# A change to a kernel

A Trainium2 kernel in raw Bass. Each change is traced through the code before it is run; then its result is given, and at the end why.

## The kernel

This version passes the check below. Parts that the changes do not touch are left out, as marked.

~~~python
from contextlib import ExitStack
import numpy as np
import concourse.bass as bass
from concourse import mybir
ALU = mybir.AluOpType
ACT = mybir.ActivationFunctionType
AX = mybir.AxisListType
F32 = mybir.dt.float32
BF16 = mybir.dt.bfloat16
B, L, D = 2, 2048, 512
T = B * L
P = 128
KD = D // P
LC = 77
N0 = 16
CH = 8
G = D // CH
TAU = 16
NJ = L // TAU
CW = B * NJ
GB = 4
SQ = 10
LV = 7
class Scope:
    def __init__(self, nc, ctx, stage):
        self.nc, self.ctx, self.stage, self.sems, self.free = nc, ctx, stage, [], {}
        ctx.callback(self.close)
    def start(self):
        for sem in self.sems:
            self.nc.gpsimd.sem_inc(sem, 1 + self.free.get(sem.name, 0))
        self.nc.all_engine_barrier()
    def close(self):
        if self.sems:
            self.nc.clear_and_free_semaphores(self.sems)
            self.nc.all_engine_barrier()
    def sb(self, name, shape, dt=F32):
        return self.ctx.enter_context(self.nc.sbuf_tensor(f"{self.stage}_{name}", shape, dt))
    def ps(self, name, shape, dt=F32):
        return self.ctx.enter_context(self.nc.psum_tensor(f"{self.stage}_{name}", shape, dt))
    def sem(self, name, free=0):
        self.sems.append(self.nc.alloc_semaphore(name=f"{self.stage}_{name}"))
# ... lines 42 to 245 stand in the diff
        s = Scope(nc, ctx, "ssm")
        msk, idn = s.sb("msk", [P, P]), s.sb("idn", [P, P])
        U = s.sb("U", [P, 2, GB, CW])
        tpk = s.sb("tpk", [P, G, 16])
        bd = s.sb("bd", [P, 2, 2, GB, P])
        tb = s.sb("tb", [P, 2, GB, P])
        ob = s.sb("ob", [P, 2, GB, P])
        rg = s.sb("rg", [P, 2, GB, P])
        S = s.sb("S", [P, 2, GB, CW])
        Y = s.sb("Y", [P, 2, GB, CW])
        psa = s.ps("psa", [P, 2, GB, CW])
        psb = s.ps("psb", [P, 2, GB, CW])
        cst, toep = s.sem("cst"), s.sem("toep")
        loaded, stored, bdr, tob, trd, rgd, vmm, sev, kmm, kad, ymm, yev = [
            [s.sem(f"{n}{u}") for u in range(2)] for n in
            ("loaded", "stored", "bdr", "tob", "trd", "rgd", "vmm", "sev", "kmm", "kad", "ymm", "yev")]
        s.start()
        block = ctx.enter_context(nc.Block())
        xv = xgp.rearrange("(h g c) t j -> h g (c t) j", g=GB, c=CH)
        yv = ygp.rearrange("(h g c) t j -> h g (c t) j", g=GB, c=CH)
        LD = GB
        @block.sync
        def _(sp):
            sp.dma_start(msk[:], mask).then_inc(cst, 16)
            sp.dma_start(idn[:], ident).then_inc(cst, 16)
            for t in range(TAU):
                sp.dma_start(tpk[t:P:TAU],
                             hp_d[:, TAU - t:2 * TAU - t].rearrange("(g c) k -> c g k", c=CH)).then_inc(toep, 16)
            with sp.Fori(0, HB // 2) as i:
                for u in range(2):
                    hb = i * 2 + u
                    sp.wait_ge(ymm[u], 1 + i)
                    for g in range(GB):
                        sp.dma_start(U[:, u, g], xv[bass.ds(hb, 1), g].rearrange("a p j -> (a p) j")).then_inc(loaded[u], 16)
        @block.scalar
        def _(act):
            with act.Fori(0, HB // 2) as i:
                for u in range(2):
                    act.wait_ge(trd[u], 1 + i + 1)
                    nc.scalar.copy(rg[:, u], psa[:, u, :, 0:P]).then_inc(rgd[u], 1)
                for u in range(2):
                    act.wait_ge(vmm[u], 1 + i + 1)
                    nc.scalar.copy(S[:, u], psa[:, u]).then_inc(sev[u], 1)
                for u in range(2):
                    act.wait_ge(ymm[u], 1 + i + 1)
                    act.wait_ge(stored[u], 1 + i * (16 * GB))
                    nc.scalar.copy(Y[:, u], psa[:, u]).then_inc(yev[u], 1)
                    act.wait_ge(yev[u], 1 + i + 1)
                    for g in range(GB):
                        act.dma_start(yv[bass.ds(i * 2 + u, 1), g].rearrange("a p j -> (a p) j"), Y[:, u, g]).then_inc(stored[u], 16)
            for u in range(2):
                act.wait_ge(stored[u], 1 + HB // 2 * 16 * GB)
        @block.gpsimd
        def _(pool):
            pool.wait_ge(cst, 33)
            with pool.Fori(0, HB // 2) as i:
                for u in range(2):
                    pool.wait_ge(kmm[u], 1 + i * LV)
                    expand(nc.gpsimd, bd[:, u, 1], keep["bk"][:, bass.ds((i * 2 + u) * GB, GB)], msk[:]).then_inc(bdr[u], 1)
                    expand(nc.gpsimd, bd[:, u, 0], keep["pw"][:, 0, bass.ds((i * 2 + u) * GB, GB)], msk[:]).then_inc(bdr[u], 1)
                for l in range(1, LV):
                    for u in range(2):
                        if l == 1:
                            pool.wait_ge(trd[u], 1 + i + 1)
                        else:
                            pool.wait_ge(kmm[u], 1 + i * LV + l - 1)
                        expand(nc.gpsimd, bd[:, u, l % 2], keep["pw"][:, l, bass.ds((i * 2 + u) * GB, GB)], msk[:]).then_inc(bdr[u], 1)
        @block.vector
        def _(dve):
            dve.wait_ge(cst, 33)
            dve.wait_ge(toep, 1 + 16 * TAU)
            with dve.Fori(0, HB // 2) as i:
                for u in range(2):
                    dve.wait_ge(ymm[u], 1 + i)
                    expand(nc.vector, tb[:, u], tpk[:, bass.ds((i * 2 + u) * GB, GB)], msk[:]).then_inc(tob[u], 1)
                    expand(nc.vector, ob[:, u], keep["ck"][:, bass.ds((i * 2 + u) * GB, GB)], msk[:]).then_inc(tob[u], 1)
                for l in range(LV):
                    for u in range(2):
# ... lines 324 to 326 left out
                        dve.wait_ge(kmm[u], 1 + i * LV + l + 1)
                        if l:
                            dve.wait_ge(kad[u], 1 + i * LV + l)
                        sv = S[:, u].rearrange("p g (b j) -> p g b j", b=B)[:, :, :, sh:]
                        kv = psb[:, u].rearrange("p g (b j) -> p g b j", b=B)[:, :, :, sh:]
                        nc.vector.tensor_tensor(sv, sv, kv, ALU.add).then_inc(kad[u], 1)
        @block.tensor
        def _(pe):
            pe.wait_ge(cst, 33)
            with pe.Fori(0, HB // 2) as i:
                for u in range(2):
                    pe.wait_ge(bdr[u], 1 + i * (LV + 1) + 1)
# ... lines 339 to 348 left out
                for l in range(LV):
                    for u in range(2):
                        sh = 1 << l
                        pe.wait_ge(bdr[u], 1 + i * (LV + 1) + l + 2)
                        if l == 0:
                            pe.wait_ge(sev[u], 1 + i + 1)
                        pe.wait_ge(kad[u], 1 + i * LV + l)
# ... lines 356 to 360 left out
                for u in range(2):
                    pe.wait_ge(tob[u], 1 + i * 2 + 2)
                    pe.wait_ge(kad[u], 1 + i * LV + LV)
# ... lines 364 to 369 left out
def context_stage(nc, ctx_t, w, rows, keep, ident):
    with ExitStack() as ctx:
# ... lines 372 to 381 left out
        ps = s.ps("ps", [P, 8, 512])
        ld, ones, mm, ev = s.sem("ld"), s.sem("ones"), s.sem("mm"), s.sem("ev")
        s.start()
        block = ctx.enter_context(nc.Block())
        @block.sync
        def _(sp):
            sp.dma_start(cx[:], ctx_t.rearrange("(k p) n -> p k n", p=P)).then_inc(ld, 16)
            for n in names:
                sp.dma_start(W[n][:], w[n].rearrange("(k p) e -> p k e", p=P)).then_inc(ld, 16)
            for t, n in ((bv0, "bv0"), (bk1, "bk1"), (bq0, "bq0"), (bv1, "bv1")):
                sp.dma_start(t[:], w[n]).then_inc(ld, 16)
        @block.gpsimd
        def _(pool):
            nc.gpsimd.memset(one[:], 1.0).then_inc(ones, 1)
        @block.tensor
        def _(pe):
            pe.wait_ge(ld, 1 + 16 * (1 + len(names) + 4))
            pe.wait_ge(ones, 2)
            for a, (wn, src) in enumerate((("wk0_t", cx), ("wv0_t", cx), ("wk1", cx))):
                for e in range(KD):
                    if a == 2:
                        pe.wait_ge(ev, 2)
                    for k in range(KD):
                        last = nc.tensor.matmul(ps[:, (a % 2) * 4 + e, 0:NC], W[wn][:, k, e * P:(e + 1) * P], src[:, k], start=(k == 0), stop=(k == KD - 1))
                last.then_inc(mm, 1)
            pe.wait_ge(ev, 3)
# ... lines 408 to 414 left out
            last.then_inc(mm, 1)
            pe.wait_ge(ev, 4)
# ... lines 417 to 419 left out
            last.then_inc(mm, 1)
            pe.wait_ge(ev, 5)
            for e in range(KD):
                last = nc.tensor.matmul(ps[0:1, 4, 0:NC], bq0[:, e:e + 1], kp[:, e], start=(e == 0), stop=(e == KD - 1))
            last.then_inc(mm, 1)
        @block.scalar
        def _(act):
            act.wait_ge(mm, 2)
            nc.scalar.copy(kp[:], ps[:, 0:4, 0:NC]).then_inc(ev, 1)
            act.wait_ge(mm, 3)
            for e in range(KD):
                last = nc.scalar.activation(vp[:, e], ps[:, 4 + e, 0:NC], ACT.Identity, bias=bv0[:, e:e + 1])
            last.then_inc(ev, 1)
            act.wait_ge(mm, 4)
            for e in range(KD):
                last = nc.scalar.activation(keep["k1"][:, e], ps[:, e, 0:NC], ACT.Identity, bias=bk1[:, e:e + 1])
            last.then_inc(ev, 1)
            act.wait_ge(mm, 5)
            nc.scalar.copy(keep["v1"][:], ps[0:LC, 4:6])
            nc.scalar.copy(keep["vo0"][0:LC], ps[0:LC, 6:8]).then_inc(ev, 1)
            act.wait_ge(mm, 6)
            nc.scalar.copy(keep["m0"][:], ps[:, 0:4, 0:NC])
            act.wait_ge(mm, 7)
            nc.scalar.copy(keep["c0"][:], ps[0:1, 4, 0:NC]).then_inc(ev, 1)
# ... lines 444 to 452 left out
        self.stats, self.seen, self.aggr, self.root, self.rstd = [
            s.sem(f"{name}_{n}") for n in ("stats", "seen", "aggr", "root", "rstd")]
# ... lines 455 to 467 left out
def attn0_stage(nc, ygp, x_d, gamma, beta, bo, ident, keep, x2_d, amax_d):
    SC = float(D) ** -0.5
    with ExitStack() as ctx:
        s = Scope(nc, ctx, "at0")
        idn = s.sb("idn", [P, P])
# ... lines 473 to 483 left out
        r2, x2 = s.sb("r2", [P, NU, D]), s.sb("x2", [P, NU, D])
# ... lines 485 to 489 left out
        na, nb, nd = Norms(s, "na"), Norms(s, "nb"), Norms(s, "nd")
# ... lines 491 to 494 left out
        block = ctx.enter_context(nc.Block())
# ... lines 496 to 525 left out
                sp.sem_inc(q["seen"])
# ... lines 527 to 529 left out
                sp.sem_inc(q["seen"])
# ... lines 531 to 535 left out
                    sp.sem_inc(q["seen"])
# ... lines 537 to 550 left out
        def _(pool):
            nc.gpsimd.memset(one[:], 1.0).then_inc(q["set"], 1)
            nc.gpsimd.memset(eps[:], EPS).then_inc(q["set"], 1)
            nc.gpsimd.memset(pt[:], 1.0).then_inc(q["set"], 1)
            pool.wait_ge(q["cst"], 1 + 16 * 5)
            with pool.Fori(0, NB) as i:
                for u in range(NU):
                    pool.wait_ge(q["aok"], 1 + i * NU + u + 1)
                    nc.gpsimd.tensor_tensor(a[:, u], a[:, u], gm[:], ALU.mult).then_inc(q["agm"], 1)
                    pool.wait_ge(q["agm"], 1 + i * NU + u + 1)
                    nc.gpsimd.tensor_tensor(a[:, u], a[:, u], bt[:], ALU.add).then_inc(q["abt"], 1)
# ... lines 562 to 717 left out
TB = 512
def weights_stage(nc, w_up, w_gate, w_down, ident, upT, gateT, downT):
    with ExitStack() as ctx:
        s = Scope(nc, ctx, "wq")
        idn = s.sb("idn", [P, P])
# ... lines 723 to 725 left out
        ps = s.ps("ps", [P, 4, 512])
        ld = [s.sem("ld0"), s.sem("ld1")]
        idl, mx, sk, iv, t1, t2, t3, tr, ev = [s.sem(n) for n in ("idl", "mx", "sk", "iv", "t1", "t2", "t3", "tr", "ev")]
        tiles = [(w_up, upT, j) for j in range(4)] + [(w_gate, gateT, j) for j in range(4)] + [(w_down, downT, j) for j in range(4)]
        s.start()
        block = ctx.enter_context(nc.Block())
        @block.sync
        def _(sp):
            sp.dma_start(idn[:], ident).then_inc(idl, 16)
            for n, (src, _, j) in enumerate(tiles):
                if n >= NB:
                    sp.wait_ge(tr, 1 + 12 * (n - NB + 1))
                if n < 8:
                    sp.dma_start(w[:, n % NB].rearrange("p (r d) -> p r d", r=3), src.rearrange("(j r p) d -> j p r d", r=3, p=P)[j]).then_inc(ld[n % NB], 16)
                else:
                    sp.dma_start(w[:, n % NB], src[j * P:(j + 1) * P]).then_inc(ld[n % NB], 16)
        @block.vector
        def _(dve):
            for n in range(len(tiles)):
                b = n % NB
                wb = w[:, b].rearrange("p (a e) -> p a e", e=32)
                dve.wait_ge(ld[b], 1 + 16 * (n // NB + 1))
                nc.vector.tensor_reduce(sc[:, b], wb, AX.X, ALU.max, apply_absolute_value=True).then_inc(mx, 1)
                dve.wait_ge(mx, 1 + n + 1)
                nc.vector.tensor_scalar(sc[:, b], sc[:, b], 1.0 / 7.0, 1e-12, ALU.mult, ALU.max).then_inc(sk, 1)
                dve.wait_ge(sk, 1 + n + 1)
                nc.vector.reciprocal(inv[:, b], sc[:, b]).then_inc(iv, 1)
                dve.wait_ge(iv, 1 + n + 1)
                nc.vector.tensor_tensor(wb, wb, inv[:, b].unsqueeze(2).broadcast_to([P, HID // 32, 32]), ALU.mult).then_inc(t1, 1)
                dve.wait_ge(t1, 1 + n + 1)
                nc.vector.tensor_scalar(w[:, b], w[:, b], MAGIC, MAGIC, ALU.add, ALU.subtract).then_inc(t2, 1)
                dve.wait_ge(t2, 1 + n + 1)
                nc.vector.tensor_tensor(wb, wb, sc[:, b].unsqueeze(2).broadcast_to([P, HID // 32, 32]), ALU.mult).then_inc(t3, 1)
        @block.tensor
        def _(pe):
            pe.wait_ge(idl, 17)
            m = 0
            for n in range(len(tiles)):
                pe.wait_ge(t3, 1 + n + 1)
                for k in range(12):
                    if m >= 16:
                        pe.wait_ge(ev, 1 + m // 4 - 3)
                    nc.tensor.transpose(ps[:, (m // 4) % 4, (m % 4) * P:(m % 4 + 1) * P], w[:, n % NB, k * P:(k + 1) * P], idn[:]).then_inc(tr, 1)
                    m += 1
        @block.scalar
        def _(act):
            for n, (_, dst, j) in enumerate(tiles):
                for q in range(3):
                    m = 3 * n + q
                    act.wait_ge(tr, 1 + 4 * (m + 1))
                    src = ps[:, m % 4].rearrange("p (k o) -> p k o", k=4)
                    if n < 8:
                        o = dst[:, :, (3 * j + q) * P:(3 * j + q + 1) * P]
                    else:
                        o = dst[:, 4 * q:4 * q + 4, j * P:(j + 1) * P]
                    nc.scalar.copy(o, src).then_inc(ev, 1)
# ... lines 782 to 785 left out
        self.col, self.red, self.chain, self.ok = [s.sem(f"{name}_{n}") for n in ("col", "red", "chain", "ok")]
# ... lines 787 to 804 left out
def ffn_stage(nc, R, downT, ident, x2_d, amx_d, up_d, gate_d, g2_d, x3_d):
# ... lines 806 to 809 left out
    with ExitStack() as ctx:
        s = Scope(nc, ctx, "ff")
        idn = s.sb("idn", [P, P])
# ... lines 813 to 823 left out
        ps = s.ps("ps", [P, 8, TB])
# ... lines 825 to 830 left out
        idl, aml, xin, qa, qb, trd, tev, mm, ev, mxd, mset = [s.sem(n) for n in ("idl", "aml", "xin", "qa", "qb", "trd", "tev", "mm", "ev", "mxd", "mset")]
        a1, a2, sg, b1, b2, pr, gm, un = [s.sem(n) for n in ("a1", "a2", "sg", "b1", "b2", "pr", "gm", "un")]
        c1, c2, c3, c4, cmx = [s.sem(n) for n in ("c1", "c2", "c3", "c4", "cmx")]
        d1, d2, d3, dpr, r1, r2, dmm, res, rin, yok, yst = [s.sem(n) for n in ("d1", "d2", "d3", "dpr", "r1", "r2", "dmm", "res", "rin", "yok", "yst")]
# ... lines 835 to 840 left out
        block = ctx.enter_context(nc.Block())
# ... lines 842 to 847 left out
        def _(sp):
# ... lines 849 to 896 left out
            for n in range(NB):
                v, cols = n % 2, slice(n * TB, (n + 1) * TB)
# ... lines 899 to 1033 left out
        def _(dve):
# ... lines 1035 to 1107 left out
            def product(n):
                v = n % 2
                dve.wait_ge(d2, 1 + n + 1)
                dve.wait_ge(d3, 1 + n + 1)
                nc.vector.scalar_tensor_tensor(out=zd[v], in0=zd[v], scalar=MAGIC, in1=gd[v], op0=ALU.subtract, op1=ALU.mult).then_inc(dpr, 1)
# ... lines 1113 to 1144 left out
def dram(nc, name, shape, dt=F32):
    return nc.dram_tensor(name, shape, dt, kind="Internal").ap()
# ... lines 1147 to 1156 left out
NS = 16
NX = 2 * NS + 1
def inner_stage(nc, x3_d, ident, win_t, conv_w, conv_b, xp_t, dtw, dtb, a_log, sel_b, keepA, viol, u_d, dt_d, w_d, xd_d, xt_d):
    NB = T // TB
    with ExitStack() as ctx:
        s = Scope(nc, ctx, "in")
        idn = s.sb("idn", [P, P])
# ... lines 1164 to 1183 left out
        ps = s.ps("ps", [P, 2, TB])
# ... lines 1185 to 1187 left out
        cst, idl, ones, xin, rmm, rev, xic, cvc, cv, halo = [s.sem(n) for n in ("cst", "idl", "ones", "xin", "rmm", "rev", "xic", "cvc", "cv", "halo")]
        uok, xdm, xde, pdm, ab, rl, ex, p1, w1, r0, pt1 = [s.sem(n) for n in ("uok", "xdm", "xde", "pdm", "ab", "rl", "ex", "p1", "w1", "r0", "pt1")]
        ln, ds, dtk, wk, xr_, umd, xst, xts = [s.sem(n) for n in ("ln", "ds", "dtk", "wk", "xr", "umd", "xst", "xts")]
# ... lines 1191 to 1194 left out
        block = ctx.enter_context(nc.Block())
# ... lines 1196 to 1201 left out
        def _(sp):
# ... lines 1203 to 1207 left out
            for n in range(NB + 2):
                m, l = n - 1, n - 2
                cols, back, last = [slice(i * TB, (i + 1) * TB) for i in (n, m, l)]
# ... lines 1211 to 1508 left out
TC = 1024
def scan_stage(nc, keepA, viol, ident, win_t, dt_d, w_d, xd_d, xt_d, y_d, z_d):
    NCH = T // TC
    CPB = NCH // B
    NU_ = NCH * CB * NS
    CU = CB * NS
    RX, RZ = 4, 4
    with ExitStack() as ctx:
        s = Scope(nc, ctx, "sc")
        idn = s.sb("idn", [P, P])
# ... lines 1519 to 1528 left out
        A = s.ps("A", [P, 2, TC])
        yp = s.ps("yp", [P, TC])
        zp = s.ps("zp", [P, 2, TB])
        cst, f1, f2, f3, ex, db, sn, cd, yev, yst, zm, zev, zst, seen = [
            s.sem(n) for n in ("cst", "f1", "f2", "f3", "ex", "db", "sn", "cd", "yev", "yst", "zm", "zev", "zst", "seen")]
        cp, mm, hcs = s.sem("cp", free=2), s.sem("mm", free=RZ), s.sem("hcs", free=8)
# ... lines 1535 to 1538 left out
        block = ctx.enter_context(nc.Block())
# ... lines 1540 to 1549 left out
        UZ = 8
        NT = NU_ // UZ
        @block.sync
        def _(sp):
            sp.dma_start(idn[:], ident).then_inc(cst, 16)
            def load_dt_w(j):
                i, c = divmod(j, CB)
                cols = slice(i * TC, (i + 1) * TC)
                sp.dma_start(dt[:, j % 2], dt_d[c * P:(c + 1) * P, cols]).then_inc(din[j % 2], 16)
                sp.dma_start(w[:, j % 2], w_d[c * P:(c + 1) * P, cols]).then_inc(din[j % 2], 16)
            def load_b_c(i, n):
                cols = slice(i * TC, (i + 1) * TC)
# ... lines 1562 to 1751 left out
def outer_stage(nc, ln_g, ln_b, skip, wout_t, y_d, u_d, z_d, x3_d, x4_d):
    with ExitStack() as ctx:
# ... lines 1754 to 1759 left out
        sq, u = s.sb("sq", [P, CB, TB]), s.sb("u", [P, CB, TB])
# ... lines 1761 to 1769 left out
        block = ctx.enter_context(nc.Block())
# ... lines 1771 to 1787 left out
                sp.sem_inc(q["seen"])
# ... lines 1789 to 1791 left out
                sp.sem_inc(q["seen"])
# ... lines 1793 to 1796 left out
                sp.sem_inc(q["seen"])
# ... lines 1798 to 1800 left out
                sp.sem_inc(q["seen"])
# ... lines 1802 to 1804 left out
                sp.sem_inc(q["seen"])
# ... lines 1806 to 1825 left out
        def _(pool):
            nc.gpsimd.memset(mean[:], 1.0 / DI).then_inc(q["cst"], 16)
            nc.gpsimd.memset(eps[:], EPS).then_inc(q["cst"], 16)
            def gate(n, v):
                for c in range(CB):
                    pool.wait_ge(q["zs"], 1 + n + 1)
                    pool.wait_ge(q["du"], 1 + n * CB + c + 1)
                    nc.gpsimd.tensor_tensor(z[:, v, c], y[:, v, c], z[:, v, c], ALU.mult).then_inc(q["gz"], 1)
            blocks(pool, gate, lambda n, m, v, more: gate(n, v), lambda m, v: None)
# ... lines 1835 to 1930 left out
def final_stage(nc, x4_d, ident, wq, bq, wo_, bo, rhs_t, keep, out_d):
    SC = 1.0 / float(np.sqrt(np.float32(HD)))
    HK = HB4 * LC
    with ExitStack() as ctx:
        s = Scope(nc, ctx, "fi")
        idn = s.sb("idn", [P, P])
# ... lines 1937 to 1962 left out
        block = ctx.enter_context(nc.Block())
# ... lines 1964 to 2002 left out
        def _(pool):
            nc.gpsimd.memset(one[:], 1.0).then_inc(q["set"], 1)
            nc.gpsimd.memset(eps[:], EPS).then_inc(q["set"], 1)
            nc.gpsimd.memset(kbd[:], 0.0).then_inc(q["zero"], 1)
            def attention(n):
                pool.wait_ge(q["pv"], 1 + n * KD)
                pool.sem_inc(q["seen"])
                nc.gpsimd.tensor_copy(vc[:], keep["v1"][:, batch(n)].rearrange("p a d -> p (a d)")).then_inc(q["vals"], 1)
                for a in range(NU):
                    pool.wait_ge(q["rpo"], 1 + n * NU + a + 1)
                    nc.gpsimd.tensor_tensor(pr[:, a % 2], pr[:, a % 2], rp[:, a % 2].unsqueeze(2).broadcast_to([P, NH, LC]), ALU.mult).then_inc(q["prn"], 1)
            blocks(lambda n, v: attention(n), lambda n, m, v, more: attention(n), lambda m, v: None, pool)
        @block.tensor
        def _(pe):
# ... lines 2017 to 2047 left out
            def turn(n, a, m, more=False):
                pe.wait_ge(q["prn"], 1 + n * NU + a + 1)
                for j in range(KD):
                    if more:
                        pe.wait_ge(q["qe"], 1 + n * KD + KD + j + 1)
                    elif a:
                        pe.wait_ge(q["pte"], 1 + n * (NU * KD) + (a - 1) * KD + j + 1)
                    elif m is not None:
                        pe.wait_ge(q["res"], 1 + m * NU + j + 1)
                    for h in range(HB4):
                        last = nc.tensor.transpose(big[0:LC, j, h * P:(h + 1) * P], pr[:, a % 2, j * HB4 + h], idn[:])
                    last.then_inc(q["ptr"], 1)
# ... lines 2060 to 2113 left out
        def _(act):
            act.wait_ge(q["set"], 3)
            act.wait_ge(q["wt"], 1 + KD)
            nc.scalar.copy(rq[:], big[:]).then_inc(q["wte"], 1)
            nc.scalar.copy(rg[:], scp[:, 0]).then_inc(q["wte"], 1)
            act.wait_ge(q["cst"], 1 + 16 * 6)
            def queries(n):
                for k in range(KD):
                    act.wait_ge(q["xtr"], 1 + n * KD + k + 1)
                    nc.scalar.copy(xt[:, k], big[:, k]).then_inc(q["xte"], 1)
                for e in range(KD):
                    act.wait_ge(q["qm"], 1 + n * KD + e + 1)
                    nc.scalar.activation(qt[:, e], big[:, e], ACT.Identity, bias=bqs[:, e:e + 1]).then_inc(q["qe"], 1)
# ... lines 2127 to 2135 left out
            def attended(n):
                act.wait_ge(q["om"], 1 + n * NU)
                for e in range(KD):
                    act.wait_ge(q["pv"], 1 + n * KD + e + 1)
                    nc.scalar.copy(att[:, e], big[:, e]).then_inc(q["ate"], 1)
            def integers(m):
                act.wait_ge(q["im"], 1 + m * NU)
                for a in range(NU):
                    act.wait_ge(q["qtr"], 1 + m * NU + a + 1)
                    nc.scalar.copy(qbt[:, a].rearrange("p k t -> p (k t)"), big[:, a]).then_inc(q["qte"], 1)
# ... lines 2146 to 2171 left out
        def _(dve):
            dve.wait_ge(q["cst"], 1 + 16 * 6)
# ... lines 2174 to 2179 left out
            for e in range(KD):
                nc.vector.tensor_scalar(q5[:, e], q5[:, e], ri[:, e:e + 1], MAGIC, ALU.mult, ALU.add).then_inc(q["w2"], 1)
# ... lines 2182 to 2187 left out
            for g in range(HB4):
                rows = slice(g * HD, (g + 1) * HD)
                for b in range(B):
                    nc.vector.tensor_copy(kbd[rows, b, :, g * LC:(g + 1) * LC], keep["k1"][rows, :, b * LC:(b + 1) * LC]).then_inc(q["keys"], 1)
# ... lines 2192 to 2202 left out
            def sums(n, a):
                dve.wait_ge(q["ex"], 1 + n * NU + a + 1)
                nc.vector.tensor_reduce(sm[:, a % 2], pr[:, a % 2], AX.X, ALU.add).then_inc(q["smo"], 1)
                dve.wait_ge(q["smo"], 1 + n * NU + a + 1)
                nc.vector.reciprocal(rp[:, a % 2], sm[:, a % 2]).then_inc(q["rpo"], 1)
            def residual(m, v):
                for a in range(NU):
                    dve.wait_ge(q["om"], 1 + m * NU + a + 1)
                    nc.vector.tensor_tensor(r5[:, a], big[:, a], x[:, v, a], ALU.add).then_inc(q["res"], 1)
            def norm_round(m):
# ... lines 2213 to 2227 left out
                for a in range(NU):
                    nc.vector.tensor_scalar(q5[:, a], x5[:, a], li[:, a:a + 1], MAGIC, ALU.mult, ALU.add).then_inc(q["qa"], 1)
# ... lines 2230 to 2232 left out
            def finish(m):
# ... lines 2234 to 2236 left out
                for a in range(NU):
                    dve.wait_ge(q["ia"], 1 + m * NU + a + 1)
                    nc.vector.tensor_tensor(q5[:, a], q5[:, a], x5[:, a], ALU.add).then_inc(q["ib"], 1)
# ... lines 2240 to 2244 left out
                    n6.apply(nc, x5[:, a], q5[:, a], a).then_inc(q["ok"], 1)
            def pair(n, m, v, more):
                less_max(n, 0)
                sums(n, 0)
                less_max(n, 1)
                sums(n, 1)
                if m is not None:
                    residual(m, 1 - v)
                less_max(n, 2)
                sums(n, 2)
                less_max(n, 3)
                sums(n, 3)
                if m is not None:
                    norm_round(m)
                    finish(m)
            def back(m, v):
                residual(m, v)
                norm_round(m)
                finish(m)
            blocks(lambda n, v: pair(n, None, v, True), pair, back, dve)
def build(nc, x_d, x_t, ctx_t, w, ident, mask, e0, sel, out_d):
    with ExitStack() as ctx:
        sb = lambda n, sh: ctx.enter_context(nc.sbuf_tensor("keep_" + n, sh, F32))
        keep = {"k1": sb("k1", [P, KD, B * LC]), "v1": sb("v1", [LC, B, D])}
        keepA, viol = sb("A", [P, NS]), sb("viol", [P, 3])
        d = {n: dram(nc, "d_" + n, sh) for n, sh in (
# ... lines 2271 to 2281 stand in the diff
                ("m0", [P, KD, B * LC]), ("c0", [1, B * LC]), ("vo0", [LC + 1, B, D]))})
            context_stage(nc, ctx_t, w, None, keep, ident)
            attn0_stage(nc, d["yg"], x_d, w["gamma"], w["beta"], w["bo0"], ident, keep, d["x2"], d["amx"])
        ffn_layer(nc, w["w_up"], w["w_gate"], w["w_down"], ident, d["x2"], d["amx"], d["x3"])
        inner_stage(nc, d["x3"], ident, w["win_t"], w["conv_w"], w["conv_b"], w["xp"], w["dtw"], w["dtb"], w["a_log"], sel,
                    keepA, viol, d["u"], d["dt"], d["w"], d["xd"], d["xt"])
        scan_stage(nc, keepA, viol, ident, w["win_t"], d["dt"], d["w"], d["xd"], d["xt"], d["y"], d["z"])
        outer_stage(nc, w["ln_g"], w["ln_b"], w["skip"], w["wout_t"], d["y"], d["u"], d["z"], d["x3"], d["x4"])
        final_stage(nc, d["x4"], ident, w["wq1"], w["bq1"], w["wo1"], w["bo1"], w["rhs_t"], keep, out_d)
def kernel(**inp):
    import concourse.bacc as bacc
    from concourse.bass_utils import run_bass_kernel_spmd
    C = np.ascontiguousarray
    a = {k: np.asarray(v) for k, v in inp.items()}
    L0, X0, F0, L1, X1 = "L0_attn_", "L0_xattn_", "L0_ffn_", "L1_attn_", "L1_xattn_"
    def col(v):
        return C(v.reshape(-1, P).T)
    def rep(v):
        return C(np.broadcast_to(v.reshape(1, -1), (P, v.size)))
    def pk(v):
        return C(v.reshape(G, CH, N0, -1).transpose(1, 2, 0, 3).reshape(P, G, -1))
    d_pk = np.zeros((CH, TAU, G), np.float32)
    d_pk[:, 0, :] = a[L0 + "Dp"].reshape(G, CH).T
    e0 = np.zeros((CH, TAU, 1), np.float32)
    e0[:, 0] = 1
    mask = np.zeros((CH, N0, CH, N0), np.float32)
    for c in range(CH):
        mask[c, :, c, :] = 1
    sel = np.zeros((NX, P), np.float32)
    sel[1:1 + NS] = 1
    A = a[L0 + "A"]
    arrays = {
        "x_d": C(a["x"].reshape(T, D)), "x_t": C(a["x"].reshape(T, D).T), "ctx_t": C(a["ctx_1024"].reshape(B * LC, D).T),
        "ident": np.eye(P, dtype=np.float32), "mask": mask.reshape(P, P), "e0": e0.reshape(P, 1), "sel": sel,
        "Wg_t": C(a[L0 + "Wg"].T), "bg": col(a[L0 + "bg"]), "a_pk": pk(A),
        "b_pk": C(pk(a[L0 + "Bp"])[:, :, 0]), "c_pk": C(pk(a[L0 + "Cp"])[:, :, 0]), "d_pk": d_pk.reshape(P, G), "gamma": rep(a[L0 + "gamma"]), "beta": rep(a[L0 + "beta"]),
        "wk0_t": C(a[X0 + "Wk"].T), "wq0": C(a[X0 + "Wq"]), "wv0_t": C(a[X0 + "Wv"].T), "wo0_t": C(a[X0 + "Wo"].T),
        "bv0": col(a[X0 + "bv"]), "bq0": col(a[X0 + "bq"]), "bo0": C(a[X0 + "bo"].reshape(1, D)),
        "w_up": C(a[F0 + "w_up"]), "w_gate": C(a[F0 + "w_gate"]), "w_down": C(a[F0 + "w_down"]),
        "win_t": C(a[L1 + "in_proj_w"].T), "conv_w": C(a[L1 + "conv_w"].reshape(CB, P, 4).transpose(1, 0, 2)), "conv_b": col(a[L1 + "conv_b"]),
        "xp": C(a[L1 + "x_proj_w"].T.reshape(CB, P, NX).transpose(1, 0, 2)),
        "dtw": col(a[L1 + "dt_proj_w"][:, 0]), "dtb": col(a[L1 + "dt_proj_b"]), "a_log": rep(a[L1 + "A_log"]), "skip": col(a[L1 + "D"]),
        "wout_t": C(a[L1 + "out_proj_w"].T), "ln_g": col(a[L1 + "ln_g"]), "ln_b": col(a[L1 + "ln_b"]),
        "wq1": C(a[X1 + "Wq"]), "wk1": C(a[X1 + "Wk"]), "wv1": C(a[X1 + "Wv"]), "wo1": C(a[X1 + "Wo"]), "bq1": col(a[X1 + "bq"]), "bk1": col(a[X1 + "bk"]),
        "bv1": C(a[X1 + "bv"].reshape(1, D)), "bo1": C(a[X1 + "bo"].reshape(1, D)), "rhs_t": C(a["L1_ffn_rhs"].T),
    }
    nc = bacc.Bacc("TRN2", target_bir_lowering=False, num_devices=1)
    ap = {n: nc.dram_tensor(n, v.shape, mybir.dt.from_np(v.dtype), kind="ExternalInput").ap() for n, v in arrays.items()}
    out_d = nc.dram_tensor("out", (T, D), F32, kind="ExternalOutput").ap()
    build(nc, ap["x_d"], ap["x_t"], ap["ctx_t"], ap, ap["ident"], ap["mask"], ap["e0"], ap["sel"], out_d)
    r = run_bass_kernel_spmd(nc, [arrays], core_ids=[0])
    return r.results[0]["out"].reshape(B, L, D)
~~~

## The check

Each version is built for the chip and then run in the instruction-level simulator with its race detector on. The run must end, and the outputs must be finite and agree with the reference within bounds. A version can fail by a data race, a semaphore race, a deadlock, NaN or inf, wrong values, a read of memory that it has not written, or a refusal by the build. The simulator fills memory that was never written with NaN and refuses most reads of bytes that still belong to an earlier tile. The race detector takes semaphore waits and drains, with what follows from them, as order. Queue order serves between TensorE's matmuls and transposes, except in the row-tile case below; on another engine it does not order a compute instruction's write after an earlier compute instruction's read, whatever the distance. It also counts as data races, when nothing orders them, two engines on one PSUM bank and 32-partition quadrant, reads included; two matmuls from different row tiles of one tiling mode into one bank and quadrant; and two Pool instructions in which different Q7 cores both read or both write the same 16 partitions, the cores being counted from each operand's start partition. A wait on an engine's compute instruction covers its earlier compute instructions. Most reads of SBUF or PSUM bytes last written under another tensor's name are refused, padding included.

## Change 1, to the kernel above

~~~diff
--- before.py
+++ after.py
@@ -42,204 +42,193 @@
         if free:
             self.free[self.sems[-1].name] = free
         return self.sems[-1]
-def gate_stage(nc, x_t, wg_t, bg, xgp):
-    NT = 512
-    with ExitStack() as ctx:
-        s = Scope(nc, ctx, "gate")
-        w = s.sb("w", [P, KD, D])
-        bias = s.sb("bias", [P, KD])
-        x = s.sb("x", [P, 2, KD, NT])
-        g = s.sb("g", [P, 2, KD, NT])
-        xg = s.sb("xg", [P, KD, TAU, CW])
-        ps = s.ps("ps", [P, 2, KD, NT])
-        w_in, x_in, x_free = s.sem("w_in"), [s.sem("x_in0"), s.sem("x_in1")], s.sem("x_free")
-        mm, gated, prod, stored = s.sem("mm"), s.sem("gated"), s.sem("prod"), s.sem("stored")
-        s.start()
-        block = ctx.enter_context(nc.Block())
-        x_v = x_t.rearrange("(k p) t -> p k t", p=P)
-        @block.sync
-        def _(sp):
-            sp.dma_start(w[:], wg_t.rearrange("(k p) e -> p k e", p=P)).then_inc(w_in, 16)
-            sp.dma_start(bias[:], bg).then_inc(w_in, 16)
-            with sp.Fori(0, T // NT // 2) as i:
-                for u in range(2):
-                    sp.wait_ge(prod, 1 + i * (2 * KD))
-                    sp.dma_start(x[:, u], x_v[:, :, bass.ds(i * 2 * NT + u * NT, NT)]).then_inc(x_in[u], 16)
-            for k in range(KD):
-                sp.wait_ge(prod, 1 + T // NT * KD)
-                sp.dma_start(xgp.rearrange("(k p) t j -> k p t j", p=P)[k], xg[:, k]).then_inc(stored, 16)
-            sp.wait_ge(stored, 1 + 16 * KD)
-        @block.tensor
-        def _(pe):
-            pe.wait_ge(w_in, 33)
-            with pe.Fori(0, T // NT // 2) as i:
-                for u in range(2):
-                    pe.wait_ge(x_in[u], 1 + i * 16 + 16)
-                    pe.wait_ge(gated, 1 + i * (2 * KD))
-                    for e in range(KD):
-                        for k in range(KD):
-                            last = nc.tensor.matmul(ps[:, u, e], w[:, k, e * P:(e + 1) * P], x[:, u, k],
-                                                    start=(k == 0), stop=(k == KD - 1))
-                        last.then_inc(mm, 1)
-        @block.scalar
-        def _(act):
-            act.wait_ge(w_in, 33)
-            with act.Fori(0, T // NT // 2) as i:
-                for u in range(2):
-                    act.wait_ge(prod, 1 + i * (2 * KD))
-                    for e in range(KD):
-                        act.wait_ge(mm, 1 + i * (2 * KD) + (u * KD + e + 1))
-                        nc.scalar.activation(g[:, u, e], ps[:, u, e], ACT.Sigmoid,
-                                             bias=bias[:, e:e + 1]).then_inc(gated, 1)
-        @block.vector
-        def _(dve):
-            with dve.Fori(0, T // NT // 2) as i:
-                for u in range(2):
-                    dve.wait_ge(x_in[u], 1 + i * 16 + 16)
-                    for e in range(KD):
-                        dve.wait_ge(gated, 1 + i * (2 * KD) + (u * KD + e + 1))
-                        o = xg[:, e, :, bass.ds(i * 64 + u * 32, NT // TAU)]
-                        nc.vector.tensor_tensor(o, x[:, u, e].rearrange("p (j t) -> p t j", t=TAU),
-                                                g[:, u, e].rearrange("p (j t) -> p t j", t=TAU),
-                                                ALU.mult).then_inc(prod, 1)
 def expand(eng, out, packed, mask):
     n = packed.shape[1]
     return eng.tensor_tensor(out.rearrange("p g (c m) -> p g c m", m=16),
                              packed.unsqueeze(2).broadcast_to([P, n, CH, 16]),
                              mask.rearrange("p (c m) -> p c m", m=16).unsqueeze(1).broadcast_to([P, n, CH, 16]), ALU.mult)
-def powers_stage(nc, a_pk, b_pk, c_pk, dp_pk, e0, mask, ident, keep, hp_d):
+def gate_powers_stage(nc, x_t, wg_t, bg, xgp, a_pk, b_pk, c_pk, dp_pk, e0, mask, ident, keep, hp_d):
     HB = G // GB
     NS = 4
+    NI = HB // NS
+    NT = 512
+    STEPS = [(i, m, u) for i in range(NI) for m in range(SQ) for u in range(NS)]
+    TILES = T // NT * KD
+    EVERY = len(STEPS) // TILES
+    HM = 6
     with ExitStack() as ctx:
-        s = Scope(nc, ctx, "pow")
+        s = Scope(nc, ctx, "gp")
         msk, idn = s.sb("msk", [P, P]), s.sb("idn", [P, P])
         e0s = s.sb("e0s", [P, 1])
         zero = s.sb("zero", [P, KD, TAU])
-        ain, bin_, cin, dp = s.sb("ain", [P, G, 16]), s.sb("bin", [P, G]), s.sb("cin", [P, G]), s.sb("dp", [P, G])
+        acin, bin_, dp = s.sb("acin", [P, G, 17]), s.sb("bin", [P, G]), s.sb("dp", [P, G])
+        w, bias = s.sb("w", [P, KD, D]), s.sb("bias", [P, KD])
+        x = s.sb("x", [P, 2, KD, NT])
+        xg = s.sb("xg", [P, KD, TAU, CW])
         r1 = s.sb("r1", [P, NS, GB, 16])
         r2 = s.sb("r2", [P, NS, GB, 33])
         pbd = s.sb("pbd", [P, NS, GB, P])
         tbd = s.sb("tbd", [P, NS, GB, P])
+        cbd = s.sb("cbd", [P, NS, GB, P])
         h, ht = s.sb("h", [P, G]), s.sb("ht", [G, P])
-        ps1 = s.ps("ps1", [P, NS, GB, P])
-        ps2 = s.ps("ps2", [P, NS, GB, P])
-        cst, zset, seen, out_d, h_tr, h_te = s.sem("cst"), s.sem("zset"), s.sem("seen"), s.sem("out_d"), s.sem("h_tr"), s.sem("h_te")
-        init, p_bd, t_bd, sq, ev1, ev2, kept, c_bd, h_mm, h_ok = [
+        pg = s.ps("pg", [P, KD, NT])
+        pp = s.ps("pp", [P, NS, 512])
+        ps1 = pp[:, :, 0:4 * 16].rearrange("p u (g n) -> p u g n", g=GB)
+        ps2 = pp[:, :, 64:64 + 4 * 64].rearrange("p u (g n) -> p u g n", g=GB)
+        cst, zset, out_d, h_tr, h_te, h_ok = [s.sem(n) for n in ("cst", "zset", "out_d", "h_tr", "h_te", "h_ok")]
+        w_in, x_in = s.sem("w_in"), [s.sem("x_in0"), s.sem("x_in1")]
+        mm, gated, prod, stored = s.sem("mm"), s.sem("gated"), s.sem("prod"), s.sem("stored")
+        init, p_bd, t_bd, sq, ev, kept, c_bd, h_mm = [
             [s.sem(f"{n}{u}") for u in range(NS)] for n in
-            ("init", "p_bd", "t_bd", "sq", "ev1", "ev2", "kept", "c_bd", "h_mm", "h_ok")]
+            ("init", "p_bd", "t_bd", "sq", "ev", "kept", "c_bd", "h_mm")]
         s.start()
         block = ctx.enter_context(nc.Block())
-        E2 = 2 * 5 + (SQ - 5)
-        def written(m):
-            return 2 * m if m <= 5 else 10 + (m - 5)
+        x_v = x_t.rearrange("(k p) t -> p k t", p=P)
+        KEPT = LV + 1
+        def groups(i, u):
+            return slice((i * NS + u) * GB, (i * NS + u + 1) * GB)
+        def powers_kept(i, m):
+            return 1 + i * KEPT + max(m - 2, 0) + (1 if m >= 4 else 0)
+        def evicted(i, m):
+            return 1 + i * SQ + m + 1
         @block.sync
         def _(sp):
-            for t, v in ((msk, mask), (idn, ident), (e0s, e0), (ain, a_pk), (bin_, b_pk), (cin, c_pk), (dp, dp_pk)):
+            sp.dma_start(acin[:, :, 0:16], a_pk).then_inc(cst, 16)
+            sp.dma_start(acin[:, :, 16], c_pk).then_inc(cst, 16)
+            for t, v in ((bin_, b_pk), (msk, mask), (idn, ident), (e0s, e0), (dp, dp_pk)):
                 sp.dma_start(t[:], v).then_inc(cst, 16)
+            sp.dma_start(w[:], wg_t.rearrange("(k p) e -> p k e", p=P)).then_inc(w_in, 16)
+            sp.dma_start(bias[:], bg).then_inc(w_in, 16)
+            for nb in range(T // NT):
+                if nb >= 2:
+                    sp.wait_ge(prod, 1 + (nb - 1) * KD)
+                sp.dma_start(x[:, nb % 2], x_v[:, :, nb * NT:(nb + 1) * NT]).then_inc(x_in[nb % 2], 16)
             sp.wait_ge(zset, 2)
             sp.dma_start(hp_d.rearrange("(k p) t -> p k t", p=P)[:, :, 0:TAU], zero[:]).then_inc(out_d, 16)
             sp.wait_ge(h_te, 2)
             sp.dma_start(hp_d[:, TAU:2 * TAU].rearrange("(g c) t -> g c t", c=CH), ht[:].rearrange("g (c t) -> g c t", t=TAU)).then_inc(out_d, 16)
+            sp.wait_ge(prod, 1 + TILES)
+            for k in range(KD):
+                sp.dma_start(xgp.rearrange("(k p) t j -> k p t j", p=P)[k], xg[:, k]).then_inc(stored, 16)
             sp.wait_ge(out_d, 33)
+            sp.wait_ge(stored, 1 + 16 * KD)
         @block.gpsimd
         def _(pool):
             nc.gpsimd.memset(zero[:], 0.0).then_inc(zset, 1)
             pool.wait_ge(cst, 1 + 16 * 7)
-            with pool.Fori(0, HB // NS) as i:
-                for m in range(SQ):
-                    for u in range(NS):
-                        if m == 0:
-                            pool.wait_ge(init[u], 1 + i * 4 + 4)
-                        else:
-                            pool.wait_ge(ev2[u], 1 + i * E2 + written(m))
-                        expand(nc.gpsimd, pbd[:, u], r2[:, u, :, 0:16], msk[:]).then_inc(p_bd[u], 1)
-                for u in range(NS):
-                    pool.wait_ge(sq[u], 1 + i * SQ + SQ)
-                    expand(nc.gpsimd, pbd[:, u], r2[:, u, :, 16:32], msk[:]).then_inc(c_bd[u], 1)
+            for i, m, u in STEPS:
+                if m == 0:
+                    pool.wait_ge(t_bd[u], 1 + i * SQ)
+                    pool.wait_ge(sq[u], 1 + max(i * SQ - SQ + 4, 0))
+                    expand(nc.gpsimd, pbd[:, u], acin[:, groups(i, u), 0:16], msk[:]).then_inc(p_bd[u], 1)
+                else:
+                    pool.wait_ge(ev[u], evicted(i, m - 1))
+                    expand(nc.gpsimd, pbd[:, u], r2[:, u, :, 0:16], msk[:]).then_inc(p_bd[u], 1)
+                if m == HM - 1:
+                    pool.wait_ge(h_mm[u], 1 + i)
+                    expand(nc.gpsimd, cbd[:, u], r2[:, u, :, 16:32], msk[:]).then_inc(c_bd[u], 1)
         @block.tensor
         def _(pe):
             pe.wait_ge(cst, 1 + 16 * 7)
-            with pe.Fori(0, HB // NS) as i:
-                for m in range(SQ):
-                    n = 2 ** m if m < 4 else 0
-                    for u in range(NS):
-                        pe.wait_ge(t_bd[u], 1 + i * SQ + m + 1)
-                        if m == 0:
-                            pe.wait_ge(h_ok[u], 1 + i)
-                        else:
-                            pe.wait_ge(ev2[u], 1 + i * E2 + written(m))
-                        if 1 <= m <= 4:
-                            pe.wait_ge(ev1[u], 1 + i * 4 + m)
-                        for g in range(GB):
-                            if n:
-                                nc.tensor.matmul(ps1[:, u, g, 0:n], pbd[:, u, g], r1[:, u, g, 16 - n:16], start=True, stop=True)
-                            last = nc.tensor.matmul(ps2[:, u, g, 0:16 + max(n, int(m == 4))], tbd[:, u, g],
-                                                    r2[:, u, g, 0:16 + max(n, int(m == 4))], start=True, stop=True)
-                        last.then_inc(sq[u], 1)
-                for u in range(NS):
+            def gate_part(r):
+                t, k = r // KD, r % KD
+                nb, e = t // KD, t % KD
+                if r == 0:
+                    pe.wait_ge(w_in, 33)
+                if t >= KD:
+                    pe.wait_ge(prod, 1 + t - KD + 1)
+                pe.wait_ge(x_in[nb % 2], 1 + nb // 2 * 16 + 16)
+                last = nc.tensor.matmul(pg[:, e], w[:, k, e * P:(e + 1) * P], x[:, nb % 2, k], start=(k == 0), stop=(k == KD - 1))
+                if k == KD - 1:
+                    last.then_inc(mm, 1)
+            for c, (i, m, u) in enumerate(STEPS):
+                n = 2 ** m if m < 4 else 0
+                if c % EVERY < KD:
+                    gate_part(c // EVERY * KD + c % EVERY)
+                pe.wait_ge(t_bd[u], 1 + i * SQ + m + 1)
+                if m:
+                    pe.wait_ge(ev[u], evicted(i, m - 1))
+                if m == 1:
+                    pe.wait_ge(init[u], 1 + i * 2 + 2)
+                if m == HM:
                     pe.wait_ge(c_bd[u], 1 + i + 1)
                     for g in range(GB):
-                        last = nc.tensor.matmul(ps1[:, u, g, 64:65], pbd[:, u, g], r1[:, u, g, 15:16], start=True, stop=True)
+                        last = nc.tensor.matmul(ps1[:, u, g, 8:9], cbd[:, u, g], r1[:, u, g, 15:16], start=True, stop=True)
                     last.then_inc(h_mm[u], 1)
-            for u in range(NS):
-                pe.wait_ge(h_ok[u], 1 + HB // NS)
-            nc.tensor.transpose(ps2[0:G, 0, 0], h[:], idn[:]).then_inc(h_tr, 1)
+                for g in range(GB):
+                    gg = (i * NS + u) * GB + g
+                    if n:
+                        nc.tensor.matmul(ps1[:, u, g, 0:n], pbd[:, u, g], r1[:, u, g, 16 - n:16] if m else bin_[:, gg:gg + 1],
+                                         start=True, stop=True)
+                    cols = 16 + max(n, int(m == 4))
+                    last = nc.tensor.matmul(ps2[:, u, g, 0:cols], tbd[:, u, g], r2[:, u, g, 0:cols] if m else acin[:, gg, 0:cols],
+                                            start=True, stop=True)
+                last.then_inc(sq[u], 1)
+            pe.wait_ge(h_ok, 1 + HB)
+            pe.wait_ge(prod, 1 + TILES)
+            nc.tensor.transpose(pg[0:G, 0, 0:P], h[:], idn[:]).then_inc(h_tr, 1)
         @block.scalar
         def _(act):
             act.wait_ge(cst, 1 + 16 * 7)
-            with act.Fori(0, HB // NS) as i:
-                def groups(u):
-                    return bass.ds((i * NS + u) * GB, GB)
-                for u in range(NS):
-                    act.wait_ge(h_mm[u], 1 + i)
-                    act.wait_ge(kept[u], 1 + i * (LV + 2))
-                    act.sem_inc(seen)
-                    nc.scalar.copy(r2[:, u, :, 0:16], ain[:, groups(u)]).then_inc(init[u], 1)
-                    nc.scalar.copy(r1[:, u, :, 15], bin_[:, groups(u)]).then_inc(init[u], 1)
-                    nc.scalar.copy(r2[:, u, :, 16], cin[:, groups(u)]).then_inc(init[u], 1)
-                    act.wait_ge(init[u], 1 + i * 4 + 3)
-                    nc.scalar.copy(keep["bk"][:, groups(u), 15], bin_[:, groups(u)]).then_inc(init[u], 1)
-                for m in range(SQ):
-                    for u in range(NS):
-                        n = 2 ** m if m < 4 else 0
-                        if n:
-                            act.wait_ge(sq[u], 1 + i * SQ + m + 1)
-                            nc.scalar.copy(r1[:, u, :, 16 - 2 * n:16 - n], ps1[:, u, :, 0:n]).then_inc(ev1[u], 1)
-                        if m >= 3:
-                            act.wait_ge(ev2[u], 1 + i * E2 + written(m + 1))
-                            act.sem_inc(seen)
-                            nc.scalar.copy(keep["pw"][:, m - 3, groups(u)], r2[:, u, :, 0:16]).then_inc(kept[u], 1)
-                        if m == 4:
-                            act.wait_ge(ev1[u], 1 + i * 4 + 4)
-                            nc.scalar.copy(keep["bk"][:, groups(u), 0:15], r1[:, u, :, 0:15]).then_inc(kept[u], 1)
-                            nc.scalar.copy(keep["ck"][:, groups(u)], r2[:, u, :, 17:33]).then_inc(kept[u], 1)
+            act.wait_ge(w_in, 33)
+            for c, (i, m, u) in enumerate(STEPS):
+                if m == 0:
+                    act.wait_ge(sq[u], 1 + i * SQ)
+                    act.wait_ge(kept[u], 1 + i * KEPT)
+                    nc.scalar.copy(r1[:, u, :, 15], bin_[:, groups(i, u)]).then_inc(init[u], 1)
+                    nc.scalar.copy(r2[:, u, :, 16], acin[:, groups(i, u), 16]).then_inc(init[u], 1)
+                if m >= 3:
+                    act.wait_ge(ev[u], evicted(i, m))
+                    nc.scalar.copy(keep["pw"][:, m - 3, groups(i, u)], r2[:, u, :, 0:16]).then_inc(kept[u], 1)
+                if m == 4:
+                    nc.scalar.copy(keep["bk"][:, groups(i, u)], r1[:, u])
+                    nc.scalar.copy(keep["ck"][:, groups(i, u)], r2[:, u, :, 17:33]).then_inc(kept[u], 1)
+                if c % EVERY == EVERY - 1:
+                    t = c // EVERY
+                    act.wait_ge(mm, 1 + t + 1)
+                    nc.scalar.activation(pg[:, t % KD], pg[:, t % KD], ACT.Sigmoid, bias=bias[:, t % KD:t % KD + 1]).then_inc(gated, 1)
             act.wait_ge(h_tr, 2)
-            nc.scalar.copy(ht[:], ps2[0:G, 0, 0]).then_inc(h_te, 1)
+            nc.scalar.copy(ht[:], pg[0:G, 0, 0:P]).then_inc(h_te, 1)
         @block.vector
         def _(dve):
             dve.wait_ge(cst, 1 + 16 * 7)
-            with dve.Fori(0, HB // NS) as i:
-                for m in range(SQ + 1):
-                    for u in range(NS):
-                        if m:
-                            k = m - 1
-                            dve.wait_ge(sq[u], 1 + i * SQ + m)
-                            n = 2 ** k if k < 4 else 0
-                            if n:
-                                nc.vector.tensor_copy(r2[:, u, :, 16 + n:16 + 2 * n], ps2[:, u, :, 16:16 + n]).then_inc(ev2[u], 1)
-                            if k == 4:
-                                nc.vector.tensor_copy(r2[:, u, :, 32:33], ps2[:, u, :, 16:17]).then_inc(ev2[u], 1)
-                            if k >= 4:
-                                dve.wait_ge(kept[u], 1 + i * (LV + 2) + (1 if k == 4 else k - 1))
-                            nc.vector.tensor_copy(r2[:, u, :, 0:16], ps2[:, u, :, 0:16]).then_inc(ev2[u], 1)
-                        if m < SQ:
-                            dve.wait_ge(p_bd[u], 1 + i * SQ + m + 1)
-                            nc.vector.transpose(tbd[:, u].rearrange("p g n -> p (g n)"), pbd[:, u].rearrange("p g n -> p (g n)")).then_inc(t_bd[u], 1)
-                for u in range(NS):
-                    dve.wait_ge(h_mm[u], 1 + i + 1)
-                    hb = bass.ds((i * NS + u) * GB, GB)
-                    nc.vector.scalar_tensor_tensor(out=h[:, hb], in0=ps1[:, u, :, 64], scalar=e0s[:, 0:1], in1=dp[:, hb],
-                                                   op0=ALU.add, op1=ALU.add).then_inc(h_ok[u], 1)
+            def product(t):
+                nb, e = t // KD, t % KD
+                dve.wait_ge(gated, 1 + t + 1)
+                dve.wait_ge(x_in[nb % 2], 1 + nb // 2 * 16 + 16)
+                o = xg[:, e, :, nb * (NT // TAU):(nb + 1) * (NT // TAU)]
+                nc.vector.tensor_tensor(o, x[:, nb % 2, e].rearrange("p (j t) -> p t j", t=TAU),
+                                        pg[:, e].rearrange("p (j t) -> p t j", t=TAU), ALU.mult).then_inc(prod, 1)
+            def evict(i, m, u):
+                n = 2 ** m if m < 4 else 0
+                dve.wait_ge(sq[u], 1 + i * SQ + m + 1)
+                if m == 0:
+                    dve.wait_ge(init[u], 1 + i * 2 + 2)
+                if n:
+                    nc.vector.tensor_copy(r1[:, u, :, 16 - 2 * n:16 - n], ps1[:, u, :, 0:n])
+                    nc.vector.tensor_copy(r2[:, u, :, 16 + n:16 + 2 * n], ps2[:, u, :, 16:16 + n])
+                if m == 4:
+                    nc.vector.tensor_copy(r2[:, u, :, 32:33], ps2[:, u, :, 16:17])
+                if m == HM:
+                    nc.vector.scalar_tensor_tensor(out=h[:, groups(i, u)], in0=ps1[:, u, :, 8], scalar=e0s[:, 0:1], in1=dp[:, groups(i, u)],
+                                                   op0=ALU.add, op1=ALU.add).then_inc(h_ok, 1)
+                if m >= 4:
+                    dve.wait_ge(kept[u], powers_kept(i, m - 1))
+                nc.vector.tensor_copy(r2[:, u, :, 0:16], ps2[:, u, :, 0:16]).then_inc(ev[u], 1)
+            def turn(i, m, u):
+                dve.wait_ge(p_bd[u], 1 + i * SQ + m + 1)
+                if m == 0:
+                    dve.wait_ge(sq[u], 1 + i * SQ)
+                nc.vector.transpose(tbd[:, u].rearrange("p g n -> p (g n)"), pbd[:, u].rearrange("p g n -> p (g n)")).then_inc(t_bd[u], 1)
+            for c, (i, m, u) in enumerate(STEPS):
+                if c >= NS:
+                    evict(*STEPS[c - NS])
+                    if (c - NS) % EVERY == 0 and c - NS >= EVERY:
+                        product((c - NS) // EVERY - 1)
+                turn(i, m, u)
+            for c in range(len(STEPS) - NS, len(STEPS)):
+                evict(*STEPS[c])
+            product(TILES - 1)
 def ssm_stage(nc, xgp, keep, hp_d, mask, ident, ygp):
     HB = G // GB
     with ExitStack() as ctx:
@@ -2271,11 +2260,10 @@
             ("xg", [D, TAU, CW]), ("yg", [D, TAU, CW]), ("hp", [D, 2 * TAU]),
             ("x2", [T, D]), ("amx", [P, T // P]), ("x3", [T, D]), ("x4", [T, D]),
             ("u", [DI, T]), ("z", [DI, T]), ("dt", [DI, T]), ("w", [DI, T]), ("xd", [NX, T]), ("xt", [D, T]), ("y", [DI, T]))}
-        gate_stage(nc, x_t, w["Wg_t"], w["bg"], d["xg"])
         with ExitStack() as ssm:
             kept = {n: ssm.enter_context(nc.sbuf_tensor("ssm_" + n, sh, F32)) for n, sh in (
                 ("pw", [P, LV, G, 16]), ("bk", [P, G, 16]), ("ck", [P, G, 16]))}
-            powers_stage(nc, w["a_pk"], w["b_pk"], w["c_pk"], w["d_pk"], e0, mask, ident, kept, d["hp"])
+            gate_powers_stage(nc, x_t, w["Wg_t"], w["bg"], d["xg"], w["a_pk"], w["b_pk"], w["c_pk"], w["d_pk"], e0, mask, ident, kept, d["hp"])
             ssm_stage(nc, d["xg"], kept, d["hp"], mask, ident, d["yg"])
         with ExitStack() as att:
             keep.update({n: att.enter_context(nc.sbuf_tensor("keep_" + n, sh, F32)) for n, sh in (
~~~

### Trace

**Step 1. Diff, hunk by hunk.**
- Hunk 1 removes `gate_stage` and `powers_stage` and adds `gate_powers_stage`. It is fully unrolled over `STEPS`.
- PSUM: `pg` takes 4 banks, one per `e`. `pp` takes 4 banks, one per `u`; `ps1` is columns 0..63 and `ps2` is columns 64..319.
- SBUF: `acin` joins A and c, `cbd` is new, and the buffer `g` is gone (the sigmoid is done in place in `pg`).
- Semaphores: one `ev` replaces `ev1`/`ev2`, `h_ok` is single, `init` counts 2 per turn, `kept` counts 8, and `seen` is gone.
- Hunk 2 replaces both calls in `build` by one.

**Step 2. Constants.** G=64, HB=16, NI=4, so `STEPS` has 4·10·4 = 160 entries, c = 40i+4m+u. TILES = 8·4 = 32 and EVERY = 5. `gate_part(c // EVERY * KD + c % EVERY)` covers r = 0..127, the last at c=158. The activation for t is at c=5t+4, the last at c=159. `product` runs for c-4 = 5..155, giving t = 0..30, then `product(TILES - 1)`. All 32 happen once.

**Step 3. Space and shapes.** PSUM is exactly 8 banks. SBUF in the stage is about 125 KB per partition (xg 65536, x 16384, w and three block buffers 8192 each, acin 4352), plus roughly 43 KB kept; this is below the limit of about 208 KiB. `ps1` is 4·16 columns, using 0:8 and 8:9. `ps2` is 4·64, using at most 24. All fit one bank.

**Step 4. Does PE overwrite a pp bank that DVE still reads?** For m≥1, `pe.wait_ge(ev[u], evicted(i, m - 1))` waits for the last copy of that evict, which covers the earlier ones. For m=0, i=1 there is no ev wait. PE waits `t_bd[u]` ≥ 1+10+1. That increment is `turn(1,0,0)` at c=40, issued after `evict(*STEPS[36])` = (0,9,0) on DVE, so the bank is free. ACT no longer touches pp. The `HM` matmul to `ps1[..., 8:9]` comes after the ev wait, and DVE reads it after sq for m=6. That bank is ordered.

**Step 5. pbd, tbd, cbd.** Pool at m=0, i=1 waits t_bd ≥ 11 (all ten transposes done) and sq ≥ 1+4; PE reads pbd only for m<4, so four is the right count. At m≥1 the ev wait follows both the transpose and the matmuls of m-1. `turn` at m≥1 follows the evict of (i,m-1,u), which waited sq; at m=0 it waits sq ≥ 1+10i. `cbd` is rewritten after `h_mm[u]` ≥ 1+i, the former read. All three close on printed waits.

**Step 6. r1 and r2 between ACT, DVE, PE and Pool.** ACT writes r1 column 15 and r2 column 16 after sq ≥ 1+10i and kept ≥ 1+8i. The kept count is seven powers plus one ck, which is 8. The bk copy carries no increment, but the ck copy behind it on ACT does. Pool's read of r2 16:32 at m=5 reaches ACT through c_bd, PE m=6 and sq.

DVE `evict` at m=0 waits `init` ≥ 1+2i+2 before touching r1 or r2, so it inherits ACT's kept wait. PE reads the new columns only from m=1, after `init`; at m=0 it reads `bin_` and `acin[:, gg, 0:17]`. Could ACT read its own column 15 too early in bk? It waits ev for m=4, and DVE's ev chain includes the `init` wait, so the write is complete.

**Step 7. powers_kept.** m=4 waits 1+8i+1 (power 3). m=5 waits 1+8i+3 (powers 3, 4 and ck). m=9 waits 1+8i+7. Each covers the reads that must end before r2[0:16] is rewritten. Column 32, written before that wait at m=4, was read by the previous i's ck, which `init` covers.

**Step 8. Values.** r1 fills downward: column 14 is A·b, 12:14 come from A², and so on; bk copies all 16. r2 16:32 holds c and its products, and column 32 comes from m=4, where cols = 17. Column 16 is not altered afterwards. `pw` at m=3 is A^16, taken after eviction. `cbd` with r1 column 15 gives the same product as the old pbd expansion at the end. h receives 16 increments, and PE waits h_ok ≥ 17.

**Step 9. The gate part.** PE writes bank e for t≥4 after prod ≥ 1+t-3, meaning tile t-4 is multiplied. ACT reads and writes that bank in place after `mm`; DVE reads after `gated`. The four k matmuls interleave with others in different banks; the Trainium skill's page on PSUM says `first_mm` clears only the bank it writes, so the accumulation survives. x slot nb%2 is reloaded after prod ≥ 1+(nb-1)·4: all products of nb-2, hence through mm all its matmuls. Each `x_in` has one DMA in flight, so its count cannot be met by another. DVE takes one PSUM input, as the page allows.

**Step 10. Can the in-order queues lock?** `product(t)` sits in DVE iteration 5t+9 and needs ACT step 5t+4, whose ev came at iteration 5t+8. ACT needs PE part 5t+3, which needs t_bd only up to step 5t+2 and prod t-4 from iteration 5t-11. `evict(i,0,u)` at iteration 40i+4+u needs ACT step 40i+u; every ev it follows is of a lower step. At m≥1 Pool at step c needs ev of c-4, given before `turn(c)`. The load of nb needs tile 4nb-5, multiplied at iteration 20nb-16, before PE step 20nb. No cycle appears.

**Step 11. The tail.** PE waits prod ≥ 33 before the transpose into `pg[0:G, 0, 0:P]`, so bank 0 is free. ACT reads after h_tr; h_te covers every kept copy. SP waits out_d 33 and stored 65. Both DRAM outputs land before `ssm_stage`.

**Step 12. New operands.** `acin[:, :, 16]` is a DMA destination with a step of 17 elements. The Trainium skill's DMA page describes such a last dim as one descriptor per element, which is slow but legal. The two acin DMAs touch different bytes, and every reader waits cst ≥ 113. The dropped `seen` increments had no waiter in the removed stage. Other starts are at partition 0.

**Step 13. Weighing.** No fault was found. The riskiest new access is PE's m=0 write into a pp bank without an ev wait, closed by `pe.wait_ge(t_bd[u], 1 + i * SQ + m + 1)` with DVE's order behind it. What doubt remains lies in a builder check on the strided DMA. The forecast is a pass.

Verdict before the run: it passes the check (chance of passing: 84 in 100).

### Result

The version was refused by the build.

~~~text
ValueError: Your last dimension for gp_acin ap.ap=[[1088, 128], [17, 64]] isn't contiguous! This results in O(n) DMAs for 1 element each. Fix or silence with `dma_start(..., allow_slow_non_contiguous=True)` or `with nc.allow_non_contiguous_dma(reason=...)`, which add [1, 1] padding
  line 2319, in kernel: build(nc, ap["x_d"], ap["x_t"], ap["ctx_t"], ap, ap["ident"], ap["mask"], ap["e0"], ap["sel"], out_d)
  line 2266, in build: gate_powers_stage(nc, x_t, w["Wg_t"], w["bg"], d["xg"], w["a_pk"], w["b_pk"], w["c_pk"], w["d_pk"], e0, mask, ident, kept, d["hp"])
  line 94, in gate_powers_stage: @block.sync
  line 97, in _: sp.dma_start(acin[:, :, 16], c_pk).then_inc(cst, 16)
~~~

## Trying a fix

The build refuses `sp.dma_start(acin[:, :, 16], c_pk)`, a line that the change adds. `acin` is `[P, G, 17]`, so one partition holds 64 * 17 = 1088 elements, and column 16 has the pattern `[[1088, 128], [17, 64]]`: 128 partitions, each with 64 single elements 17 apart. The last dimension has step 17, not 1, and the builder does not accept the one-element transfers that this gives. Step 12 of the trace named this access and took it as slow but legal. The removed stage loaded c into a dense `cin`. A repair has to fill each 17-element group from a source row in which A and c already stand together. Packing them in `kernel` does this with one dense DMA, while a dense staging tile would need a further on-chip copy and handshake. Six increments then reach `cst`, so its four waits must count six. No other DMA that the change adds has this slip.

~~~diff
--- before.py
+++ after.py
@@ -48,5 +48,5 @@
                              packed.unsqueeze(2).broadcast_to([P, n, CH, 16]),
                              mask.rearrange("p (c m) -> p c m", m=16).unsqueeze(1).broadcast_to([P, n, CH, 16]), ALU.mult)
-def gate_powers_stage(nc, x_t, wg_t, bg, xgp, a_pk, b_pk, c_pk, dp_pk, e0, mask, ident, keep, hp_d):
+def gate_powers_stage(nc, x_t, wg_t, bg, xgp, ac_pk, b_pk, dp_pk, e0, mask, ident, keep, hp_d):
     HB = G // GB
     NS = 4
@@ -94,6 +94,5 @@
         @block.sync
         def _(sp):
-            sp.dma_start(acin[:, :, 0:16], a_pk).then_inc(cst, 16)
-            sp.dma_start(acin[:, :, 16], c_pk).then_inc(cst, 16)
+            sp.dma_start(acin[:], ac_pk).then_inc(cst, 16)
             for t, v in ((bin_, b_pk), (msk, mask), (idn, ident), (e0s, e0), (dp, dp_pk)):
                 sp.dma_start(t[:], v).then_inc(cst, 16)
@@ -116,5 +115,5 @@
         def _(pool):
             nc.gpsimd.memset(zero[:], 0.0).then_inc(zset, 1)
-            pool.wait_ge(cst, 1 + 16 * 7)
+            pool.wait_ge(cst, 1 + 16 * 6)
             for i, m, u in STEPS:
                 if m == 0:
@@ -130,5 +129,5 @@
         @block.tensor
         def _(pe):
-            pe.wait_ge(cst, 1 + 16 * 7)
+            pe.wait_ge(cst, 1 + 16 * 6)
             def gate_part(r):
                 t, k = r // KD, r % KD
@@ -170,5 +169,5 @@
         @block.scalar
         def _(act):
-            act.wait_ge(cst, 1 + 16 * 7)
+            act.wait_ge(cst, 1 + 16 * 6)
             act.wait_ge(w_in, 33)
             for c, (i, m, u) in enumerate(STEPS):
@@ -192,5 +191,5 @@
         @block.vector
         def _(dve):
-            dve.wait_ge(cst, 1 + 16 * 7)
+            dve.wait_ge(cst, 1 + 16 * 6)
             def product(t):
                 nb, e = t // KD, t % KD
@@ -2264,5 +2263,5 @@
             kept = {n: ssm.enter_context(nc.sbuf_tensor("ssm_" + n, sh, F32)) for n, sh in (
                 ("pw", [P, LV, G, 16]), ("bk", [P, G, 16]), ("ck", [P, G, 16]))}
-            gate_powers_stage(nc, x_t, w["Wg_t"], w["bg"], d["xg"], w["a_pk"], w["b_pk"], w["c_pk"], w["d_pk"], e0, mask, ident, kept, d["hp"])
+            gate_powers_stage(nc, x_t, w["Wg_t"], w["bg"], d["xg"], w["ac_pk"], w["b_pk"], w["d_pk"], e0, mask, ident, kept, d["hp"])
             ssm_stage(nc, d["xg"], kept, d["hp"], mask, ident, d["yg"])
         with ExitStack() as att:
@@ -2302,6 +2301,6 @@
         "x_d": C(a["x"].reshape(T, D)), "x_t": C(a["x"].reshape(T, D).T), "ctx_t": C(a["ctx_1024"].reshape(B * LC, D).T),
         "ident": np.eye(P, dtype=np.float32), "mask": mask.reshape(P, P), "e0": e0.reshape(P, 1), "sel": sel,
-        "Wg_t": C(a[L0 + "Wg"].T), "bg": col(a[L0 + "bg"]), "a_pk": pk(A),
-        "b_pk": C(pk(a[L0 + "Bp"])[:, :, 0]), "c_pk": C(pk(a[L0 + "Cp"])[:, :, 0]), "d_pk": d_pk.reshape(P, G), "gamma": rep(a[L0 + "gamma"]), "beta": rep(a[L0 + "beta"]),
+        "Wg_t": C(a[L0 + "Wg"].T), "bg": col(a[L0 + "bg"]), "ac_pk": C(np.concatenate([pk(A), pk(a[L0 + "Cp"])[:, :, 0:1]], axis=2)),
+        "b_pk": C(pk(a[L0 + "Bp"])[:, :, 0]), "d_pk": d_pk.reshape(P, G), "gamma": rep(a[L0 + "gamma"]), "beta": rep(a[L0 + "beta"]),
         "wk0_t": C(a[X0 + "Wk"].T), "wq0": C(a[X0 + "Wq"]), "wv0_t": C(a[X0 + "Wv"].T), "wo0_t": C(a[X0 + "Wo"].T),
         "bv0": col(a[X0 + "bv"]), "bq0": col(a[X0 + "bq"]), "bo0": C(a[X0 + "bo"].reshape(1, D)),
~~~

`acin[:]` and `ac_pk` are both dense `[128, 64, 17]`, so the refused access is gone. Column 16 still holds c, and every reader keeps its slice. The new count is one DMA of `acin` plus five others, so `cst` ends at 97, which all four waits name. SBUF and PSUM totals do not move. The remaining risk is a race or a build limit in the new unrolled stage that the refusal hid, since no part of it has run yet. Chance of passing: 80 in 100.

The patched version passed the check.

The run confirms that the refused access was the only obstacle to the check: the unrolled stage now builds, and no race, deadlock or wrong value showed. The patched version was not run on a chip. The patch cures the fault for the check, through one dense load and with no added order. It gives up the separate kernel input `c_pk`; joining A and c in `acin`, and every overlap of the change, remain. No run tested the four `cst` waits alone. Joining A and c before the load is one repair and not the only one, contrary to "A repair has to fill each 17-element group from a source row": the staging tile named beside it, a dense tile of its own for c, or the explicit permission that the message offers would also answer this refusal. None of these was run.

## Why change 1 failed

The deciding rule is the builder's, stated in the message: a DMA whose last dimension is not contiguous is refused unless the caller permits it explicitly. The Trainium skill's DMA page supplies the ground: a strided last dimension lowers to one descriptor per element, and the data should be rearranged. Before the change, c went into its own dense `cin` through the pair `(cin, c_pk)`, so no stride arose.

On a chip. The build refuses this version, so no program exists and nothing reaches a chip.

The trace in hindsight. Step 12 went wrong. It reached the right line, saw "a step of 17 elements" and one descriptor per element, and then closed with "slow but legal". The DMA page's row describes what the pattern lowers to and advises a contiguous last dimension. Legality was inferred from that remark about cost. Step 13 placed its remaining doubt in "a builder check on the strided DMA", yet ranked it below a pass.

The printed code had the evidence: `acin` of shape `[P, G, 17]`, the integer index in `acin[:, :, 16]`, and a bare `sp.dma_start` with no permission for a non-contiguous pattern. The builder's exact rule first appears in the message.

The counts that the rest of the forecast leaned on hold in steps 2, 6 and 7: 160 steps and 32 tiles, eight `kept` increments per turn, and the `powers_kept` values 1, 3 and 7. The pass of the patched version agrees with them.

To carry over. When a change packs one tensor as a column of a wider tile, write out the [step, count] list of each DMA into it. A last dimension with a step above 1 and no explicit permission is refused by this builder, so pack the column on the host, keep a tile of its own, or give the permission and accept one descriptor per element.
